# A change to a kernel

A Trainium2 kernel in Tile for eight cores. Each change is traced through the code before it is run; then its result is given, and at the end why.

## The inputs

From the reference program:

~~~python
kernel_name = 'mk_sandwich_d1_jaxref_r4_b998a3'
~~~

The reference program's inputs, by name, type and shape, before any split over the cores:

~~~text
L0_attn_x: bfloat16 [2, 2048, 256]
L0_attn_in_proj_W: bfloat16 [2048, 256]
L0_attn_in_proj_b: bfloat16 [2048]
L0_attn_conv_w: bfloat16 [512, 4]
L0_attn_conv_b: bfloat16 [512]
L0_attn_dyn_W: bfloat16 [96, 512]
L0_attn_dyn_b: bfloat16 [96]
L0_attn_dt_c: bfloat16 [32]
L0_attn_selB_W: bfloat16 [64, 512]
L0_attn_selC_W: bfloat16 [64, 512]
L0_attn_seldt_W: bfloat16 [32, 512]
L0_attn_beta_W: bfloat16 [32, 512]
L0_attn_beta_b: bfloat16 [32]
L0_attn_rg_W: bfloat16 [32, 512]
L0_attn_rg_b: bfloat16 [32]
L0_attn_ug_W: bfloat16 [32, 512]
L0_attn_ug_b: bfloat16 [32]
L0_attn_Q_W: bfloat16 [1024, 512]
L0_attn_out_W: bfloat16 [256, 512]
L0_attn_D: bfloat16 [512]
L0_attn_rms_w: bfloat16 [256]
L0_attn_gn_w: bfloat16 [512]
L0_attn_gn_b: bfloat16 [512]
L0_ffn_Wr: bfloat16 [256, 8]
L0_ffn_W1: bfloat16 [8, 256, 1024]
L0_ffn_b1: bfloat16 [8, 1024]
L0_ffn_W2: bfloat16 [8, 1024, 256]
L0_ffn_b2: bfloat16 [8, 256]
~~~

## The kernel

This version passes the check below. Parts that the changes do not touch are left out, as marked.

~~~python
import numpy as np
import concourse.bass as bass
import concourse.tile as tile
from concourse import mybir
F32 = mybir.dt.float32
BF = mybir.dt.bfloat16
U32 = mybir.dt.uint32
AF = mybir.ActivationFunctionType
OP = mybir.AluOpType
AX = mybir.AxisListType
P = 128
H = 32
GROUPS = [list(range(8))]
def input_shard_spec():
    return {}
def _bitrev7(i):
    return int(format(i, "07b")[::-1], 2)
def _tables():
    ident = np.eye(P, dtype=np.float32)
    perm = np.zeros((P, P), np.float32)
    for i in range(P):
        perm[i, _bitrev7(i)] = 1.0
# ... lines 23 to 27 left out
    import ml_dtypes
    constb = np.concatenate([ident, perm, -ident], axis=1).astype(ml_dtypes.bfloat16)
    h = np.arange(H, dtype=np.float32)
    rope = (np.float32(1.0) / np.power(np.float32(10000.0), h / np.float32(H))).astype(np.float32)
    per = np.zeros((8, P, 240), np.float32)
    for core in range(8):
        q, b = core % 4, core // 4
        t = (q * 512 + np.arange(512, dtype=np.float32)).reshape(P, 4)
        per[core, :, :128] = (t[:, :, None] * rope[None, None, :]).reshape(P, 128)
        per[core, :, 128] = 0.0 if q == 0 else 1.0
        per[core, :, 129 + q] = 1.0
        for r in range(8):
            per[core, :, 133 + r] = 1.0 if r // 4 == b else 0.0
        for r in range(8):
            per[core, :, 144 + r] = 1.0 if r // 4 == b and r % 4 < q else 0.0
        for k in range(3):
            if k >= q:
                per[core, :, 152 + 24 * k:152 + 24 * k + 4] = 1.0
                per[core, :, 152 + 24 * k + 16:152 + 24 * k + 20] = 1.0
    return constb, gavg, per
def kernel(tc, ins, outs):
    nc = tc.nc
    V, S, T, G = nc.vector, nc.scalar, nc.tensor, nc.gpsimd
    out = outs[0]
    A = {k[len("L0_attn_"):]: v for k, v in ins.items() if k.startswith("L0_attn_")}
    Ff = {k[len("L0_ffn_"):]: v for k, v in ins.items() if k.startswith("L0_ffn_")}
    constb_np, const_np, per_np = _tables()
    constb_d = nc.inline_tensor(constb_np, name="constb")
    const_d = nc.inline_tensor(const_np, name="constt")
    per_d = nc.inline_tensor(per_np.reshape(8 * P, 240), name="pert")
    def tt(o, a, b, op, eng=V):
        return eng.tensor_tensor(o, a, b, op)
    def bc(ap, axis, n):
        ap = ap.unsqueeze(axis)
        shp = list(ap.shape)
        shp[axis] = n
        return ap.broadcast_to(shp)
    from contextlib import ExitStack
    with ExitStack() as st:
        one = st.enter_context(tc.sbuf_pool(name="one", bufs=1))
# ... lines 68 to 70 left out
        ps = [pst_.enter_context(tc.psum_pool(name="ps", bufs=8))]
        def sb(shape, dt, name, pool=one, tag=None):
            return pool.tile(shape, dt, name=name, tag=tag or name)
        def pst(shape, dt, name="psb"):
            return ps[0].tile(shape, dt, name=name, tag="psb")
        def mm(o, l, r, first, last):
            T.matmul(o, l, r, start=first, stop=last)
        constb = sb([P, 384], BF, "constb")
        nc.scalar.dma_start(out=constb[:], in_=constb_d[:, :])
        cwn = sb([P, 4, 4], BF, "cwn")
        nc.scalar.dma_start(out=cwn[:], in_=A["conv_w"][:, :].rearrange("(p t) j -> p t j", t=4))
        wnat = sb([P, 12, 256], BF, "wnat", tag="a8")
        wnz = sb([P, 4, 256], BF, "wnz", tag="zs")
        def wload(q, g):
            q.dma_start(out=wnz[:] if g == 0 else wnat[:, 4 * g - 4:4 * g, :],
                        in_=A["in_proj_W"][512 * g:512 * g + 512, :].rearrange("(n p) k -> p n k", p=P))
        wload(nc.scalar, 3)
        pid = nc.sync.partition_id()
        ecn = sb([P, 1], F32, "ecn")
        V.memset(ecn[:], float(np.e))
        ngc = sb([P, 1], F32, "ngc")
        V.memset(ngc[:], -1.0)
        eps = sb([P, 2], F32, "eps")
        V.memset(eps[:, 0:1], 1e-11)
        V.memset(eps[:, 1:2], 1e-5)
        warm = sb([1, 1], F32, "warm")
        S.activation(warm[:], eps[0:1, 1:2], AF.Abs_reciprocal_sqrt)
        xf = A["x"].flatten_outer_dims() if hasattr(A["x"], "flatten_outer_dims") else A["x"][:, :, :].flatten_outer_dims()
        xs = sb([P, 4, 256], BF, "xs")
        nc.sync.dma_start(out=xs[:], in_=xf[bass.ds(pid * 512, 512), :].rearrange("(c r) d -> c r d", r=4))
        xh = sb([4, 256], BF, "xh")
        hoff = (pid * 512 + 4092) % 4096
        nc.sync.dma_start(out=xh[:], in_=xf[bass.ds(hoff, 4), :])
        bz = A["in_proj_b"]
        rmsn = sb([2, P], BF, "rmsn")
        parn = sb([P, 6, 4], BF, "parn")
        bkr = sb([1, 1024], BF, "bkr")
        NS = 352
        brow = sb([1, NS], BF, "brow")
        V.memset(brow[:], 0.0)
        dtrow = sb([1, 32], BF, "dtrow")
        nc.gpsimd.dma_start(out=rmsn[:], in_=A["rms_w"][:].rearrange("(k p) -> k p", p=P))
        for n, src in [(5, bz[1536:2048]), (0, A["conv_b"][:])]:
            nc.gpsimd.dma_start(out=parn[:, n, :], in_=src.rearrange("(p t) -> p t", t=4))
        nc.gpsimd.dma_start(out=bkr[:], in_=bz[512:1536].unsqueeze(0))
        nc.gpsimd.dma_start(out=brow[0:1, 0:32], in_=A["dyn_b"][0:32].unsqueeze(0))
        nc.gpsimd.dma_start(out=brow[0:1, 64:96], in_=A["beta_b"][:].unsqueeze(0))
        nc.gpsimd.dma_start(out=brow[0:1, 96:128], in_=A["rg_b"][:].unsqueeze(0))
        nc.gpsimd.dma_start(out=brow[0:1, 128:160], in_=A["ug_b"][:].unsqueeze(0))
        nc.gpsimd.dma_start(out=brow[0:1, 160:224], in_=A["dyn_b"][32:96].unsqueeze(0))
        nc.gpsimd.dma_start(out=dtrow[:], in_=A["dt_c"][:].unsqueeze(0))
        for n, src in [(4, bz[0:512]), (1, A["D"][:]), (2, A["gn_w"][:]), (3, A["gn_b"][:])]:
            nc.gpsimd.dma_start(out=parn[:, n, :], in_=src.rearrange("(p t) -> p t", t=4))
        wload(nc.sync, 1)
        wload(nc.sync, 2)
        per = sb([P, 240], F32, "per")
        nc.sync.dma_start(out=per[:], in_=per_d[bass.ds(pid * P, P), :])
        snat = sb([P, 3, 512], BF, "snat", tag="e4")
        row = 0
        for w, lo, hi in [("dyn_W", 0, 32), ("seldt_W", 0, 32), ("beta_W", 0, 32), ("rg_W", 0, 32),
                          ("ug_W", 0, 32), ("dyn_W", 32, 96), ("selB_W", 0, 32), ("selB_W", 32, 64), ("selC_W", 0, 64)]:
            n, o = row // 128, row % 128
            nc.sync.dma_start(out=snat[o:o + hi - lo, n, :], in_=A[w][lo:hi, :])
            row += hi - lo
        wload(nc.sync, 0)
        qnat = sb([P, 8, 512], BF, "qnat", tag="b8")
        for g in range(2):
            nc.sync.dma_start(out=qnat[:, 4 * g:4 * g + 4, :],
                              in_=A["Q_W"][512 * g:512 * g + 512, :].rearrange("(n p) k -> p n k", p=P))
        onat = sb([P, 2, 512], BF, "onat", tag="g2")
        nc.sync.dma_start(out=onat[:], in_=A["out_W"][:, :].rearrange("(n p) k -> p n k", p=P))
        gavg_t = sb([P, 128], F32, "gavg")
        nc.sync.dma_start(out=gavg_t[:], in_=const_d[:, :])
        gavg = gavg_t[:]
        wr = sb([P, 2, 8], BF, "wr")
        nc.sync.dma_start(out=wr[:], in_=Ff["Wr"][:, :].rearrange("(k p) e -> p k e", p=P))
        b1n = sb([64, 128], BF, "b1n")
        nc.sync.dma_start(out=b1n[:], in_=Ff["b1"][:, :].rearrange("e (f p) -> (e f) p", p=P))
        ident = constb[:, 0:128]
        perm = constb[:, 128:256]
        nident = constb[:, 256:384]
        ones_r = sb([1, P], BF, "ones_r")
        V.memset(ones_r[:], 1.0)
        ones_c = sb([P, 1], BF, "ones_c")
        V.memset(ones_c[:], 1.0)
        par = sb([P, 6, 4], F32, "par")
        PIX = {"cb": 0, "D": 1, "gw": 2, "gb": 3, "bz": 4, "bv": 5}
        rmsp = sb([P, 2], F32, "rmsp")
        def pc(nm, k):
            return par[:, PIX[nm], k:k + 1]
        WT = sb([P, 2, 4, 512], BF, "WT", tag="WT8")
        def wgroup(g):
            src = wnz[:] if g == 0 else wnat[:, g - 4:g, :]
            res = []
            for kk in range(2):
                p1 = pst([P, 4, 128], BF)
                for n in range(4):
                    T.transpose(p1[:, n, :], src[:, n, kk * 128:(kk + 1) * 128], ident)
                res.append(p1)
            return g, res
        def wevac(gr, engs):
            g, res = gr
            for kk in range(2):
                p1 = res[kk]
                if g in (0, 12):
                    gi = 0 if g == 0 else 3
                    engs[kk](WT[:, kk, gi, :].rearrange("p (t q) -> p q t", t=4),
                             p1[:].rearrange("p n (q t) -> p (n q) t", t=4))
                else:
                    h0 = 16 if g == 8 else 0
                    for i in range(2):
                        engs[kk](WT[:, kk, 1 + i, :].rearrange("p (d h) -> p h d", h=H)[:, h0:h0 + 16, :],
                                 p1[:].rearrange("p n (h d i) -> p i (n h) d", h=4, i=2)[:, i, :, :])
        def keep(rhs, n):
            pw = pst([P, 512], F32)
            for _ in range(n):
                mm(pw[:, 0:rhs.shape[-1]], ident, rhs, True, True)
        keep(constb[:], 3)
        p1 = pst([P, 2], BF)
        T.transpose(p1[:], rmsn[:], ident[0:2, 0:2])
        S.copy(rmsp[:], p1[:])
        cw = sb([P, 4, 4], F32, "cw")
        V.tensor_copy(cw[:], cwn[:])
        diag = sb([P, 4, 4, P], BF, "diag", tag="d4")
        for t in range(4):
            for j in range(4):
                if j == 3 or (j == 2 and t % 2 == 1):
                    S.activation(diag[:, j, t, :], ident, AF.Copy, scale=cw[:, t, j:j + 1])
                else:
                    V.tensor_scalar(diag[:, j, t, :], ident, cw[:, t, j:j + 1], None, OP.mult)
        w12 = wgroup(12)
        wevac(w12, (S.copy, S.copy))
        keep(constb[:], 4)
        V.tensor_copy(par[:, 5], parn[:, 5])
        V.tensor_copy(par[:, 0], parn[:, 0])
        st6 = sb([P, 4, 6], F32, "st6")
        mv = sb([P, 4, 2], F32, "mv")
        mvh = sb([4, 2], F32, "mvh")
        st6h = sb([4, 6], F32, "st6h")
        rs8 = sb([P, 2, 4], F32, "rs8")
        rsh = sb([4, 1], F32, "rsh")
        xn = sb([P, 4, 256], BF, "xn", tag="h2")
        xnh = sb([4, 256], BF, "xnh")
        def xnorm(r):
            V.tensor_scalar(xn[:, r, :], xs[:, r, :], mv[:, r, 0:1], rs8[:, 0, r:r + 1], OP.subtract, OP.mult)
        for r in range(4):
            V.bn_stats(st6[:, r, :], xs[:, r, :])
            V.bn_aggr(mv[:, r, :], st6[:, r, :])
            S.activation(rs8[:, 0, r:r + 1], mv[:, r, 1:2], AF.Abs_reciprocal_sqrt, bias=eps[:, 0:1], scale=1.0 + 1e-6)
            if r >= 2:
                xnorm(r - 2)
        V.bn_stats(st6h[:], xh[:])
        xnorm(2)
        xnorm(3)
        V.bn_aggr(mvh[:], st6h[:])
        S.activation(rsh[:], mvh[:, 1:2], AF.Abs_reciprocal_sqrt, bias=eps[0:4, 0:1], scale=1.0 + 1e-6)
        V.tensor_scalar(xnh[:], xh[:], mvh[:, 0:1], rsh[:], OP.subtract, OP.mult)
        S.activation(rs8[:, 1, :], mv[:, :, 1], AF.Abs_reciprocal_sqrt, bias=eps[:, 1:2])
        w4 = wgroup(4)
        w8 = wgroup(8)
        xnT = sb([P, 2, 512], BF, "xnT")
        for kk in range(2):
            p1 = pst([P, 512], BF)
            for r in range(4):
                T.transpose(p1[:, r * 128:(r + 1) * 128], xn[:, r, kk * 128:(kk + 1) * 128], ident)
            if kk == 0:
                S.activation(xnT[:, kk, :], p1[:], AF.Copy, scale=rmsp[:, kk:kk + 1])
            else:
                V.tensor_scalar(xnT[:, kk, :], p1[:], rmsp[:, kk:kk + 1], None, OP.mult)
        xhT = sb([P, 2, 4], BF, "xhT")
        p1 = pst([P, 2, 4], BF)
        for kk in range(2):
            T.transpose(p1[:, kk, :], xnh[:, kk * 128:(kk + 1) * 128], ident[0:4, 0:4])
        for kk in range(2):
            V.tensor_scalar(xhT[:, kk, :], p1[:, kk, :], rmsp[:, kk:kk + 1], None, OP.mult)
        S.activation(warm[:], eps[0:1, 1:2], AF.Silu)
        Vp = sb([P, 4, 7, 130], BF, "Vp", tag="v4")
        p2 = pst([P, 4, 4], F32)
        for t in range(4):
            for kk in range(2):
                mm(p2[:, t, :], WT[:, kk, 3, t * 128:(t + 1) * 128], xhT[:, kk, :], kk == 0, kk == 1)
        for t in range(4):
            V.tensor_scalar(Vp[:, t, 3:7, 0], p2[:, t, :], pc("bv", t), per[:, 128:129], OP.add, OP.mult)
        uT = sb([P, 4, 512], BF, "uT")
        for t in range(4):
            p1 = pst([P, 512], F32)
            for kk in range(2):
                mm(p1[:], WT[:, kk, 3, t * 128:(t + 1) * 128], xnT[:, kk, :], kk == 0, kk == 1)
            pv = p1[:].rearrange("p (r c) -> p r c", r=4)
            if t % 2 == 0:
                S.activation(Vp[:, t, 3:7, 1:129], pv, AF.Identity, bias=pc("bv", t))
            else:
                V.tensor_scalar(Vp[:, t, 3:7, 1:129], pv, pc("bv", t), None, OP.add)
            V.tensor_copy(Vp[:, t, 0:3, 1:129], Vp[:, t, 4:7, 0:128])
        sT = sb([P, 4, NS], BF, "sT")
        def sgroup(n, rows):
            p1 = pst([P, 4, 128], BF)
            for t in range(4):
                T.transpose(p1[:, t, 0:rows], snat[0:rows, n, t:512:4], ident[0:rows, 0:rows])
            S.copy(sT[:, :, n * 128:n * 128 + rows], p1[:, :, 0:rows])
        def conv(t):
            p1 = pst([P, 4, 128], F32)
            for j in range(4):
                mm(p1[:], diag[:, j, t, :], Vp[:, t, j:j + 4, 1:129], j == 0, j == 3)
            S.activation(uT[:, t, :], p1[:].rearrange("p r c -> p (r c)"), AF.Silu, bias=pc("cb", t))
        conv(0)
        sgroup(0, 128)
        conv(1)
        sgroup(1, 128)
        sgroup(2, 96)
        wevac(w4, (V.tensor_copy, V.tensor_copy))
        wevac(w8, (V.tensor_copy, V.tensor_copy))
        w0 = wgroup(0)
        wevac(w0, (V.tensor_copy, V.tensor_copy))
        bkc = sb([1, 2, 512], BF, "bkc")
        for i in range(2):
            G.tensor_copy(bkc[:, i, :].rearrange("o (d h) -> o h d", h=H), bkr[:].rearrange("o (h d i) -> o i h d", h=H, i=2)[:, i])
        Kt = sb([P, 2, 4, 512], BF, "Kt", tag="a8")
        def kproj(r):
            for i in range(2):
                p1 = pst([P, 512], F32)
                mm(p1[:], ones_r[:], bkc[:, i, :], True, False)
                for kk in range(2):
                    mm(p1[:], xnT[:, kk, r * 128:(r + 1) * 128], WT[:, kk, 1 + i, :], False, kk == 1)
                S.copy(Kt[:, i, r, :], p1[:])
        pdt = pst([P, H], F32)
        mm(pdt[:], ones_r[:], dtrow[:], True, True)
        dtc = sb([P, H], F32, "dtc")
        pst_.close()
        pst_ = st.enter_context(ExitStack())
        php = pst_.enter_context(tc.psum_pool(name="php", bufs=1))
        ps[0] = pst_.enter_context(tc.psum_pool(name="ps1", bufs=4))
        hps = php.tile([P, 4, 512], F32, name="hps", tag="hps")
        for r in range(4):
            mm(hps[:, r, 0:NS], ones_r[:], brow[:], True, False)
        for t in range(4):
            if t < 2:
                conv(t + 2)
            for r in range(4):
                mm(hps[:, r, 0:NS], uT[:, t, r * 128:(r + 1) * 128], sT[:, t, :], False, t == 3)
        ao = sb([P, 2, 4, H], F32, "ao")
        sdt = sb([P, 4, H], F32, "sdt")
        gts = sb([P, 4, 96], F32, "gts")
        hp2 = sb([P, 4, 128], F32, "hp2", tag="hp")
        S.activation(dtc[:], pdt[:], AF.Softplus)
        S.activation(ao[:, 0], hps[:, :, 0:32], AF.Softplus)
        S.activation(sdt[:], hps[:, :, 32:64], AF.Softplus)
        S.copy(hp2[:], hps[:, :, 224:352])
        S.activation(gts[:], hps[:, :, 64:160], AF.Tanh, scale=0.5)
        for r in range(4):
            kproj(r)
        ut = sb([P, 4, 512], BF, "ut", tag="u4")
        for r in range(4):
            p1 = pst([P, 512], BF)
            for t in range(4):
                T.transpose(p1[:, t * 128:(t + 1) * 128], uT[:, t, r * 128:(r + 1) * 128], ident)
            S.copy(ut[:, r, :].rearrange("p (a t h) -> p h a t", t=4, h=H), p1[:].rearrange("p (t h a) -> p h a t", t=4, h=H))
        big = sb([P, 16384], BF, "big", tag="big")
        S5 = big[:, 0:6144].rearrange("p (s r c) -> p s r c", s=3, r=4)
        YY = big[:, 6144:12288].rearrange("p (q i j c) -> p q i j c", q=2, i=2, j=3)
        L128 = big[:, 12288:15360].rearrange("p (i j c) -> p i j c", i=2, j=3)
        sa1 = big[:, 15360:16384].rearrange("p (i c) -> p i c", i=2)
        def hs(name, tag=None):
            return sb([P, 4, H], F32, "h_" + name, tag="h_" + (tag or name))
        G.tensor_scalar(gts[:], gts[:], 0.5, 0.5, OP.mult, OP.add)
        alpha = ao[:, 0]
        beta, rg, ug = gts[:, :, 0:32], gts[:, :, 32:64], gts[:, :, 64:96]
# ... lines 338 to 340 left out
        om = hs("om")
        tt(om[:], hps[:, :, 160:192], per[:, 0:128].rearrange("p (r h) -> p r h", r=4), OP.add)
        tt(ao[:, 1], hps[:, :, 192:224], om[:], OP.add)
        den = hs("den")
        V.scalar_tensor_tensor(den[:], ao[:, 1], -1.0, ao[:, 1], OP.mult, OP.max)
        V.scalar_tensor_tensor(den[:], den[:], 1e-4, alpha, OP.add, OP.add)
        V.reciprocal(den[:], den[:])
        dt = hs("dt")
        tt(dt[:], den[:], bc(dtc[:], 1, 4), OP.mult)
        tt(dt[:], dt[:], sdt[:], OP.add)
        aw = sb([P, 2, 4, H], F32, "aw")
        V.scalar_tensor_tensor(aw[:], ao[:], 0.5, bc(dt[:], 1, 2), OP.mult, OP.mult)
        sq = sb([P, 2, 4, H], F32, "sq")
        tt(sq[:], aw[:], aw[:], OP.mult)
        qq = hs("qq")
        V.scalar_tensor_tensor(qq[:], sq[:, 0], 1.0, sq[:, 1], OP.add, OP.add)
        det = hs("det")
        V.scalar_tensor_tensor(det[:], aw[:, 0], 2.0, qq[:], OP.mult, OP.add)
        num = sb([P, 2, 4, H], F32, "num")
        lam = hs("lam")
# ... lines 361 to 367 left out
        tt(bst[:, :, 2], b1_[:], sB[:, :, 1, :], OP.mult, G)
        G.tensor_scalar(num[:, 1], aw[:, 1], 2.0, None, OP.mult)
        G.tensor_scalar(num[:, 0], qq[:], -1.0, 2.0, OP.mult, OP.add)
        V.reciprocal(det[:], det[:])
        G.tensor_scalar(lam[:], aw[:, 0], -1.0, 1.0, OP.mult, OP.add)
        tt(lam[:], lam[:], lam[:], OP.mult, G)
        tt(lam[:], lam[:], sq[:, 1], OP.add, G)
        G.tensor_scalar(lam[:], lam[:], 1e-19, None, OP.max)
        a12 = sb([P, 2, 4, H], F32, "a12")
        tt(a12[:], num[:], bc(det[:], 1, 2), OP.mult)
        for a in (1, 0):
            tt(gcf[:, :, 3 * a:3 * a + 3, :], bst[:], bc(a12[:, a], 2, 3), OP.mult)
        S.copy(gcf[:, :, 8:10, :], a12[:].rearrange("p a r h -> p r a h"))
        tt(lam[:], lam[:], det[:], OP.mult, G)
        lnl = hs("lnl", "qq")
        S.activation(lnl[:], lam[:], AF.Ln)
        vp = hs("vp", "b0")
        vq = hs("vq", "b1")
        gv = hs("gv", "lam")
        gb = hs("gb", "den")
        tt(gb[:], beta, ug, OP.mult, G)
        tt(vp[:], lnl[:], rg, OP.mult, G)
        S.activation(vp[:], vp[:], AF.Exp)
        G.tensor_scalar(vp[:], vp[:], -1.0, 1.0, OP.mult, OP.add)
        G.tensor_scalar(vp[:], vp[:], 1e-6, None, OP.max)
        S.activation(vq[:], vp[:], AF.Abs_reciprocal_sqrt)
        tt(gb[:], vp[:], gb[:], OP.mult, G)
        tt(gv[:], gb[:], vq[:], OP.mult, G)
        tt(gcf[:, :, 6, :], gv[:], sB[:, :, 0, :], OP.mult, G)
        tt(gcf[:, :, 7, :], gv[:], sB[:, :, 1, :], OP.mult, G)
        tt(S5[:, 1], Kt[:, 0], Kt[:, 1], OP.mult)
        tt(S5[:, 0], Kt[:, 0], Kt[:, 0], OP.mult)
        for r in range(4):
            S.activation(S5[:, 2, r, :], Kt[:, 1, r, :], AF.Square)
        for i in range(2):
            for r in range(4):
                tt(Kt[:, i, r, :], Kt[:, i, r, :], ut[:, r, :], OP.mult, G)
        def cf(i):
            return bc(gcf[:, :, i, :], 2, 16)
        def v4(ap):
            return ap.rearrange("p r (d h) -> p r d h", h=H)
        X = sb([P, 2, 3, 4, 512], BF, "X", tag="s24")
        def leaf(s, c):
            t = scw.tile([P, 4, 512], BF, name="lf", tag="wk")
            tt(v4(t[:]), v4(S5[:, s]), cf(c), OP.mult)
            return t
        def msum(i, j, terms):
            for r in range(4):
                p1 = pst([P, 512], F32)
                for n, (l, x) in enumerate(terms):
                    rhs = bc(gcf[:, r, x, :], 1, 16) if isinstance(x, int) else x[:, r, :].rearrange("p (d h) -> p d h", h=H)
                    mm(p1[:].rearrange("p (d h) -> p d h", h=H), l, rhs, n == 0, n == len(terms) - 1)
                S.copy(X[:, i, j, r, :], p1[:])
        pst_.close()
        pst_ = st.enter_context(ExitStack())
        ps[0] = pst_.enter_context(tc.psum_pool(name="ps3", bufs=8))
        t3 = leaf(1, 4)
        t0 = leaf(0, 0)
        msum(0, 0, [(ident, 8), (ident, t3), (nident, t0)])
        t5 = leaf(2, 2)
        msum(1, 1, [(ident, 8), (nident, t3), (nident, t5)])
        t2 = leaf(1, 1)
        t1 = leaf(0, 3)
        msum(0, 1, [(ident, 9), (nident, t2), (nident, t1)])
        t4 = leaf(2, 5)
        msum(1, 0, [(ident, t4), (nident, t2), (nident, 9)])
        for i in range(2):
            tt(v4(X[:, i, 2]), v4(Kt[:, i]), cf(6 + i), OP.mult)
        cfq = sb([P, 2, 4, 512], BF, "cfq", tag="a8")
        for i in range(2):
            for r in range(4):
                G.tensor_copy(cfq[:, i, r, :].rearrange("p (h d) -> p h d", h=H), bc(sC[:, r, i, :], 2, 16))
        def cprod(x2, x1):
            ta = scw.tile([P, 2, 3, 512], BF, name="ca", tag="wk")
            tb = scw.tile([P, 2, 3, 512], BF, name="cb", tag="wk")
            tt(ta[:], bc(x2[:, :, 0, :], 2, 3), bc(x1[:, 0, :, :], 1, 2), OP.mult)
            tt(tb[:, :, 0:2], bc(x2[:, :, 1, :], 2, 2), bc(x1[:, 1, 0:2, :], 1, 2), OP.mult)
            tt(tb[:, :, 2], x2[:, :, 1, :], bc(x1[:, 1, 2, :], 1, 2), OP.mult)
            return ta, tb
        IJ = [(i, j) for j in range(3) for i in range(2)]
        Y1 = [YY[:, 0], YY[:, 1]]
        for p in range(2):
# ... lines 450 to 452 left out
            for i, j in IJ:
                p1 = acc[i, j] = pst([P, 512], F32)
                mm(p1[:], ident, ta[:, i, j, :], True, False)
                if j == 2:
                    mm(p1[:], ident, x2[:, i, 2, :], False, False)
            for i, j in IJ:
                mm(acc[i, j][:], ident, tb[:, i, j, :], False, True)
                (V.tensor_copy if p == 1 and i == 1 else S.copy)(Y1[p][:, i, j, :], acc[i, j][:])
        keep(Y1[1][:, 0, 0, :], 8)
        Ls = {128: L128}
        ta, tb = cprod(Y1[1], Y1[0])
        acc = {}
        for i, j in IJ:
            p1 = acc[i, j] = pst([P, 4, 128], F32)
            for t in range(4):
                sl = slice(t * 128, (t + 1) * 128)
                mm(p1[:, t, :], ta[:, i, j, sl], perm, t == 0, False)
                if j == 2:
                    mm(p1[:, t, :], Y1[1][:, i, 2, sl], perm, False, False)
        for i, j in IJ:
            p1 = acc[i, j]
            for t in range(4):
                mm(p1[:, t, :], tb[:, i, j, t * 128:(t + 1) * 128], perm, False, t == 3)
            (S.copy if i == 0 else V.tensor_copy)(Ls[128][:, i, j, :].rearrange("p (c t) -> p t c", t=4), p1[:])
        def combine(dst, x2, x1, n, dt):
            ta = scr.tile([P, 2, 3, n], dt, name="ca", tag="cl")
            tb = scr.tile([P, 2, 3, n], dt, name="cb", tag="cl")
            tt(ta[:], bc(x2[:, :, 0, :], 2, 3), bc(x1[:, 0, :, :], 1, 2), OP.mult)
            tt(tb[:], bc(x2[:, :, 1, :], 2, 3), bc(x1[:, 1, :, :], 1, 2), OP.mult)
            tt(ta[:, :, 2, :], ta[:, :, 2, :], x2[:, :, 2, :], OP.add)
            tt(dst, ta[:], tb[:], OP.add)
        n = 128
        while n > 1:
            m = n // 2
            dtp = BF if m > 16 else F32
            Ls[m] = sb([P, 2, 3, 4 * m], dtp, "L%d" % m)
            combine(Ls[m][:], Ls[n][:, :, :, 4 * m:8 * m], Ls[n][:, :, :, 0:4 * m], 4 * m, dtp)
            n = m
        every = sb([P, 8, 24], F32, "every")
        with tc.collective(replica_groups=GROUPS, shared_outs=[every[:]], sems=1) as cc:
            (recv,) = cc.sems
            cc.remote_dma_broadcast_einops(every[:], Ls[1][:].rearrange("p a b c -> p (a b c)"), remote_sem=recv, repeat="R p f -> S p R f")
            cc.wait_inc(recv, 16, acquire=[every[:]])
        QT = sb([P, 4, 2, 512], BF, "QT", tag="QT8")
        for t in range(4):
            for hf in range(2):
                p1 = pst([P, 4, 128], BF)
                for n in range(4):
                    T.transpose(p1[:, n, :], qnat[:, 4 * hf + n, t:512:4], ident)
                S.copy(QT[:, t, :, 256 * hf:256 * hf + 256].rearrange("p i (n q) -> p i n q", n=4),
                       p1[:].rearrange("p n (q i) -> p i n q", i=2))
        V.tensor_copy(par[:, 1:5], parn[:, 1:5])
        qt = sb([P, 2, 4, 512], BF, "qt", tag="b8")
        for r in range(4):
            for i in range(2):
                p1 = pst([P, 512], F32)
                for t in range(4):
                    mm(p1[:], uT[:, t, r * 128:(r + 1) * 128], QT[:, t, i, :], t == 0, t == 3)
                S.copy(qt[:, i, r, :], p1[:])
        zs = sb([P, 4, 512], BF, "zs")
        for t in range(4):
            p1 = pst([P, 512], F32)
            for kk in range(2):
                mm(p1[:], WT[:, kk, 0, t * 128:(t + 1) * 128], xnT[:, kk, :], kk == 0, kk == 1)
            S.activation(zs[:, t, :], p1[:], AF.Silu, bias=pc("bz", t))
        OWT = sb([P, 4, 256], BF, "OWT")
        for hf in range(2):
            p1 = pst([P, 4, 128], BF)
            for t in range(4):
                T.transpose(p1[:, t, :], onat[:, hf, t:512:4], ident)
            S.copy(OWT[:, :, hf * 128:(hf + 1) * 128], p1[:])
        Du = sb([P, 4, 512], BF, "Du", tag="d4")
        for t in range(4):
            G.tensor_scalar(Du[:, t, :], uT[:, t, :], pc("D", t), None, OP.mult)
        rsb = sb([P, 2, 4], BF, "rsb")
        rsl = sb([P, 4], F32, "rsl")
        G.tensor_copy(rsb[:, 0], rs8[:, 1])
        tt(rsl[:], rs8[:, 1], rsb[:, 0], OP.subtract, G)
        dgx = sb([P, 2, 4, P], BF, "dgx", tag="hp")
        for r in range(4):
            G.tensor_scalar(dgx[:, 0, r, :], ident, rs8[:, 1, r:r + 1], None, OP.mult)
            G.tensor_scalar(dgx[:, 1, r, :], ident, rsl[:, r:r + 1], None, OP.mult)
        for i in range(2):
# ... lines 536 to 542 left out
        def apply_small(dst, M, s, nn):
            pr = scr.tile([P, 3, 2, nn], F32, name="pr", tag="pr")
            V.tensor_copy(pr[:, 2], M[:, :, 2, :])
            tt(pr[:, 0:2], M[:, :, 0:2, :].rearrange("p i j n -> p j i n"), bc(s, 2, 2), OP.mult)
            with nc.allow_low_precision(reason="three-term sum rounded once"):
                V.tensor_reduce(dst, pr[:].rearrange("p k i n -> p i n k"), AX.X, OP.add)
# ... lines 549 to 554 left out
        def apply(dst, M, s, nn, dt):
            ta = scr.tile([P, 2, nn], dt, name="aa", tag="cl")
            tb = scr.tile([P, 2, nn], dt, name="ab", tag="cl")
            tt(ta[:], M[:, :, 0, :], bc(s[:, 0, :], 1, 2), OP.mult)
            tt(tb[:], M[:, :, 1, :], bc(s[:, 1, :], 1, 2), OP.mult)
            tt(ta[:], ta[:], M[:, :, 2, :], OP.add)
            tt(dst, ta[:], tb[:], OP.add)
# ... lines 562 to 575 left out
        def app(r, M, s):
            ta = scw.tile([P, 2, 512], BF, name="aa", tag="wk")
            tb = scw.tile([P, 2, 512], BF, name="ab", tag="wk")
# ... lines 579 to 588 left out
        def yprod(r):
            y = scw.tile([P, 2, 512], BF, name="yp", tag="wk")
            tt(y[:], qt[:, :, r, :], sn[:, r], OP.mult, G if r == 1 else V)
            yp[r] = y
# ... lines 593 to 646 left out
        for t in (0, 1, 2, 3):
            g1 = scw.tile([P, 512], BF, name="g1", tag="wk")
# ... lines 649 to 655 left out
        def ln_stats(src, tagn):
            s6 = scr.tile([P, 6], F32, name="s6", tag="s6" + tagn)
            m2 = scr.tile([P, 2], F32, name="m2", tag="m2" + tagn)
            V.bn_stats(s6[:], src)
            V.bn_aggr(m2[:], s6[:])
            rr = scr.tile([P, 1], F32, name="rr", tag="rr" + tagn)
            S.activation(rr[:], m2[:, 1:2], AF.Abs_reciprocal_sqrt, bias=eps[:, 1:2])
            return m2, rr
# ... lines 664 to 666 left out
        def ln_coef(src, tagn):
            m2, rr = ln_stats(src, tagn)
            nb = scr.tile([P, 1], F32, name="nb", tag="nb" + tagn)
            V.scalar_tensor_tensor(nb[:], m2[:, 0:1], -1.0, rr[:], OP.mult, OP.mult)
            return rr, nb
        off = sb([P, 4], F32, "off")
        def lna(r):
            m2, rr = ln_stats(ops_[r], "a%d" % r)
            V.scalar_tensor_tensor(x2[:, r, :], ops_[r], rr[:], xs[:, r, :], OP.mult, OP.add)
            tt(off[:, r:r + 1], m2[:, 0:1], rr[:], OP.mult, G)
        def lnb(r):
            rr, nb = ln_coef(x2[:, r, :], "b%d" % r)
            S.activation(xl2[:, r, :], x2[:, r, :], AF.Identity, scale=rr[:], bias=nb[:])
# ... lines 680 to 697 left out
        for kk in range(2):
            V.tensor_scalar(pool_s[:, kk:kk + 1], pq[kk][:], 1.0 / 2048.0, None, OP.mult)
        pl = pst([P, 8], F32)
        for kk in range(2):
# ... lines 702 to 710 left out
        for kk in range(2):
# ... lines 712 to 717 left out
        p1 = pst([P, 64], BF)
# ... lines 719 to 744 left out
        for k in range(2):
# ... lines 746 to 750 left out
            w = scw.tile([P, 8, 256], BF, name="W2r", tag="wk")
# ... lines 752 to 760 left out
        ps[0] = st.enter_context(tc.psum_pool(name="ps2", bufs=4))
        pacc = st.enter_context(tc.psum_pool(name="pacc", bufs=1))
        yo = [pacc.tile([P, 512], F32, name="yo%d" % r, tag="yo%d" % r)[:, 0:256] for r in range(4)]
        done = [0, 0, 0, 0]
        def second(r, upto):
            while done[r] < upto:
                k, f = divmod(done[r], 8)
                mm(yo[r], hT[:, k, f, r * 128:(r + 1) * 128], W2s[:, k, f, :], False, done[r] == 15)
                done[r] += 1
# ... lines 770 to 785 left out
        eo = [sb([P, 8, 256], BF, "eo%d" % r, tag=tg) for r, tg in enumerate(("u4", "v4", "zs", "b8"))]
        of = out[:, :, :].flatten_outer_dims().rearrange("(R c r) d -> c R r d", R=8, r=4)
        with tc.collective(replica_groups=GROUPS, shared_outs=[e[:] for e in eo], sems=4) as cc:
            for r in range(4):
                second(r, 16)
                m2, rr = ln_stats(yo[r], "c%d" % r)
                nb = scr.tile([P, 1], F32, name="nb", tag="nbc%d" % r)
                V.scalar_tensor_tensor(nb[:], m2[:, 0:1], rr[:], off[:, r:r + 1], OP.mult, OP.add)
                at = scr.tile([P, 256], F32, name="at", tag="cl")
# ... lines 795 to 803 left out
~~~

## The check

Each version is built for the chip and then run in the instruction-level simulator with its race detector on. The run must end, and the outputs must be finite and agree with the reference within bounds. A version can fail by a data race, a semaphore race, a deadlock, NaN or inf, wrong values, a read of memory that it has not written, or a refusal by the build. The simulator fills memory that was never written with NaN and refuses most reads of bytes that still belong to an earlier tile. Tile gives a tile its slot at its first write; tiles of one tag take their slots in the order in which the code first writes them, while other ready work may be reordered; a deadlock over slots is found when the kernel is built.

## Change 1, to the kernel above

~~~diff
--- before.py
+++ after.py
@@ -45,9 +45,19 @@
                 per[core, :, 152 + 24 * k:152 + 24 * k + 4] = 1.0
                 per[core, :, 152 + 24 * k + 16:152 + 24 * k + 20] = 1.0
     return constb, gavg, per
+class _InOrder:
+    def __init__(self, tc, eng):
+        self.tc, self.eng, self.on = tc, eng, True
+    def __getattr__(self, name):
+        f = getattr(self.eng, name)
+        if not self.on:
+            return f
+        def call(*a, **k):
+            return self.tc.keep_in_program_order(f(*a, **k))
+        return call
 def kernel(tc, ins, outs):
     nc = tc.nc
-    V, S, T, G = nc.vector, nc.scalar, nc.tensor, nc.gpsimd
+    V, S, T, G = (_InOrder(tc, e) for e in (nc.vector, nc.scalar, nc.tensor, nc.gpsimd))
     out = outs[0]
     A = {k[len("L0_attn_"):]: v for k, v in ins.items() if k.startswith("L0_attn_")}
     Ff = {k[len("L0_ffn_"):]: v for k, v in ins.items() if k.startswith("L0_ffn_")}
@@ -84,7 +94,6 @@
         def wload(q, g):
             q.dma_start(out=wnz[:] if g == 0 else wnat[:, 4 * g - 4:4 * g, :],
                         in_=A["in_proj_W"][512 * g:512 * g + 512, :].rearrange("(n p) k -> p n k", p=P))
-        wload(nc.scalar, 3)
         pid = nc.sync.partition_id()
         ecn = sb([P, 1], F32, "ecn")
         V.memset(ecn[:], float(np.e))
@@ -121,6 +130,7 @@
         nc.gpsimd.dma_start(out=dtrow[:], in_=A["dt_c"][:].unsqueeze(0))
         for n, src in [(4, bz[0:512]), (1, A["D"][:]), (2, A["gn_w"][:]), (3, A["gn_b"][:])]:
             nc.gpsimd.dma_start(out=parn[:, n, :], in_=src.rearrange("(p t) -> p t", t=4))
+        wload(nc.sync, 3)
         wload(nc.sync, 1)
         wload(nc.sync, 2)
         per = sb([P, 240], F32, "per")
@@ -171,6 +181,8 @@
         def wevac(gr, engs):
             g, res = gr
             for kk in range(2):
+                if engs[kk] is None:
+                    continue
                 p1 = res[kk]
                 if g in (0, 12):
                     gi = 0 if g == 0 else 3
@@ -186,9 +198,6 @@
             for _ in range(n):
                 mm(pw[:, 0:rhs.shape[-1]], ident, rhs, True, True)
         keep(constb[:], 3)
-        p1 = pst([P, 2], BF)
-        T.transpose(p1[:], rmsn[:], ident[0:2, 0:2])
-        S.copy(rmsp[:], p1[:])
         cw = sb([P, 4, 4], F32, "cw")
         V.tensor_copy(cw[:], cwn[:])
         diag = sb([P, 4, 4, P], BF, "diag", tag="d4")
@@ -198,11 +207,10 @@
                     S.activation(diag[:, j, t, :], ident, AF.Copy, scale=cw[:, t, j:j + 1])
                 else:
                     V.tensor_scalar(diag[:, j, t, :], ident, cw[:, t, j:j + 1], None, OP.mult)
-        w12 = wgroup(12)
-        wevac(w12, (S.copy, S.copy))
-        keep(constb[:], 4)
-        V.tensor_copy(par[:, 5], parn[:, 5])
-        V.tensor_copy(par[:, 0], parn[:, 0])
+        p1 = pst([P, 2], BF)
+        T.transpose(p1[:], rmsn[:], ident[0:2, 0:2])
+        S.copy(rmsp[:], p1[:])
+        keep(constb[:], 2)
         st6 = sb([P, 4, 6], F32, "st6")
         mv = sb([P, 4, 2], F32, "mv")
         mvh = sb([4, 2], F32, "mvh")
@@ -211,81 +219,107 @@
         rsh = sb([4, 1], F32, "rsh")
         xn = sb([P, 4, 256], BF, "xn", tag="h2")
         xnh = sb([4, 256], BF, "xnh")
-        def xnorm(r):
-            V.tensor_scalar(xn[:, r, :], xs[:, r, :], mv[:, r, 0:1], rs8[:, 0, r:r + 1], OP.subtract, OP.mult)
-        for r in range(4):
+        half = sb([P, 1], F32, "half")
+        V.memset(half[:], -0.5)
+        w12 = wgroup(12)
+        xnT = sb([P, 2, 512], BF, "xnT")
+        def stats(r):
             V.bn_stats(st6[:, r, :], xs[:, r, :])
             V.bn_aggr(mv[:, r, :], st6[:, r, :])
             S.activation(rs8[:, 0, r:r + 1], mv[:, r, 1:2], AF.Abs_reciprocal_sqrt, bias=eps[:, 0:1], scale=1.0 + 1e-6)
-            if r >= 2:
-                xnorm(r - 2)
+        def xnorm(r):
+            V.tensor_scalar(xn[:, r, :], xs[:, r, :], mv[:, r, 0:1], rs8[:, 0, r:r + 1], OP.subtract, OP.mult)
+        stats(0)
+        stats(1)
+        xnorm(0)
+        wevac(w12, (S.copy, None))
+        stats(2)
+        xnorm(1)
+        wevac(w12, (None, S.copy))
+        stats(3)
+        w4 = wgroup(4)
+        xnorm(2)
+        px = [pst([P, 512], BF) for _ in range(2)]
+        def xtr(r):
+            for kk in range(2):
+                T.transpose(px[kk][:, r * 128:(r + 1) * 128], xn[:, r, kk * 128:(kk + 1) * 128], ident)
+        keep(constb[:], 2)
+        xtr(0)
+        xtr(1)
+        xtr(2)
+        wevac(w4, (S.copy, None))
+        xnorm(3)
+        xtr(3)
         V.bn_stats(st6h[:], xh[:])
-        xnorm(2)
-        xnorm(3)
         V.bn_aggr(mvh[:], st6h[:])
-        S.activation(rsh[:], mvh[:, 1:2], AF.Abs_reciprocal_sqrt, bias=eps[0:4, 0:1], scale=1.0 + 1e-6)
-        V.tensor_scalar(xnh[:], xh[:], mvh[:, 0:1], rsh[:], OP.subtract, OP.mult)
-        S.activation(rs8[:, 1, :], mv[:, :, 1], AF.Abs_reciprocal_sqrt, bias=eps[:, 1:2])
-        w4 = wgroup(4)
+        G.tensor_scalar(rsh[:], mvh[:, 1:2], 1.0 + 1e-6, 1e-11, OP.mult, OP.add)
+        tt(rsh[:], rsh[:], half[0:4], OP.pow, G)
+        G.tensor_scalar(xnh[:], xh[:], mvh[:, 0:1], rsh[:], OP.subtract, OP.mult)
         w8 = wgroup(8)
-        xnT = sb([P, 2, 512], BF, "xnT")
-        for kk in range(2):
-            p1 = pst([P, 512], BF)
-            for r in range(4):
-                T.transpose(p1[:, r * 128:(r + 1) * 128], xn[:, r, kk * 128:(kk + 1) * 128], ident)
-            if kk == 0:
-                S.activation(xnT[:, kk, :], p1[:], AF.Copy, scale=rmsp[:, kk:kk + 1])
-            else:
-                V.tensor_scalar(xnT[:, kk, :], p1[:], rmsp[:, kk:kk + 1], None, OP.mult)
-        xhT = sb([P, 2, 4], BF, "xhT")
-        p1 = pst([P, 2, 4], BF)
-        for kk in range(2):
-            T.transpose(p1[:, kk, :], xnh[:, kk * 128:(kk + 1) * 128], ident[0:4, 0:4])
-        for kk in range(2):
-            V.tensor_scalar(xhT[:, kk, :], p1[:, kk, :], rmsp[:, kk:kk + 1], None, OP.mult)
+        S.activation(xnT[:, 0, :], px[0][:], AF.Copy, scale=rmsp[:, 0:1])
+        V.tensor_scalar(xnT[:, 1, :], px[1][:], rmsp[:, 1:2], None, OP.mult)
+        V.tensor_copy(par[:, 5], parn[:, 5])
+        V.tensor_copy(par[:, 0], parn[:, 0])
+        wevac(w4, (None, V.tensor_copy))
         S.activation(warm[:], eps[0:1, 1:2], AF.Silu)
         Vp = sb([P, 4, 7, 130], BF, "Vp", tag="v4")
+        uT = sb([P, 4, 512], BF, "uT")
+        xhT = sb([P, 2, 4], BF, "xhT")
+        def vproj(t, eng):
+            p1 = pst([P, 512], F32)
+            for kk in range(2):
+                mm(p1[:], WT[:, kk, 3, t * 128:(t + 1) * 128], xnT[:, kk, :], kk == 0, kk == 1)
+            pv = p1[:].rearrange("p (r c) -> p r c", r=4)
+            if eng is S:
+                S.activation(Vp[:, t, 3:7, 1:129], pv, AF.Identity, bias=pc("bv", t))
+            else:
+                V.tensor_scalar(Vp[:, t, 3:7, 1:129], pv, pc("bv", t), None, OP.add)
+        def vshift(t):
+            V.tensor_copy(Vp[:, t, 0:3, 1:129], Vp[:, t, 4:7, 0:128])
+        vproj(0, V)
+        vproj(1, S)
+        p3 = pst([P, 2, 4], BF)
+        for kk in range(2):
+            T.transpose(p3[:, kk, :], xnh[:, kk * 128:(kk + 1) * 128], ident[0:4, 0:4])
+        wevac(w8, (S.copy, None))
+        for kk in range(2):
+            V.tensor_scalar(xhT[:, kk, :], p3[:, kk, :], rmsp[:, kk:kk + 1], None, OP.mult)
+        vproj(2, V)
+        vproj(3, S)
         p2 = pst([P, 4, 4], F32)
         for t in range(4):
             for kk in range(2):
                 mm(p2[:, t, :], WT[:, kk, 3, t * 128:(t + 1) * 128], xhT[:, kk, :], kk == 0, kk == 1)
+        ph = sb([P, 4, 4], F32, "ph")
+        tt(ph[:], p2[:], bc(par[:, 5], 2, 4), OP.add)
+        V.tensor_scalar(Vp[:, :, 3:7, 0], ph[:], per[:, 128:129], None, OP.mult)
         for t in range(4):
-            V.tensor_scalar(Vp[:, t, 3:7, 0], p2[:, t, :], pc("bv", t), per[:, 128:129], OP.add, OP.mult)
-        uT = sb([P, 4, 512], BF, "uT")
-        for t in range(4):
-            p1 = pst([P, 512], F32)
-            for kk in range(2):
-                mm(p1[:], WT[:, kk, 3, t * 128:(t + 1) * 128], xnT[:, kk, :], kk == 0, kk == 1)
-            pv = p1[:].rearrange("p (r c) -> p r c", r=4)
-            if t % 2 == 0:
-                S.activation(Vp[:, t, 3:7, 1:129], pv, AF.Identity, bias=pc("bv", t))
-            else:
-                V.tensor_scalar(Vp[:, t, 3:7, 1:129], pv, pc("bv", t), None, OP.add)
-            V.tensor_copy(Vp[:, t, 0:3, 1:129], Vp[:, t, 4:7, 0:128])
+            vshift(t)
         sT = sb([P, 4, NS], BF, "sT")
         def sgroup(n, rows):
             p1 = pst([P, 4, 128], BF)
             for t in range(4):
                 T.transpose(p1[:, t, 0:rows], snat[0:rows, n, t:512:4], ident[0:rows, 0:rows])
-            S.copy(sT[:, :, n * 128:n * 128 + rows], p1[:, :, 0:rows])
+            V.tensor_copy(sT[:, :, n * 128:n * 128 + rows], p1[:, :, 0:rows])
         def conv(t):
             p1 = pst([P, 4, 128], F32)
             for j in range(4):
                 mm(p1[:], diag[:, j, t, :], Vp[:, t, j:j + 4, 1:129], j == 0, j == 3)
             S.activation(uT[:, t, :], p1[:].rearrange("p r c -> p (r c)"), AF.Silu, bias=pc("cb", t))
+        sgroup(0, 128)
+        wevac(w8, (None, S.copy))
         conv(0)
-        sgroup(0, 128)
-        conv(1)
         sgroup(1, 128)
         sgroup(2, 96)
-        wevac(w4, (V.tensor_copy, V.tensor_copy))
-        wevac(w8, (V.tensor_copy, V.tensor_copy))
-        w0 = wgroup(0)
-        wevac(w0, (V.tensor_copy, V.tensor_copy))
+        conv(1)
         bkc = sb([1, 2, 512], BF, "bkc")
         for i in range(2):
             G.tensor_copy(bkc[:, i, :].rearrange("o (d h) -> o h d", h=H), bkr[:].rearrange("o (h d i) -> o i h d", h=H, i=2)[:, i])
+        G.tensor_scalar(rs8[:, 1, :], mv[:, :, 1], 1e-5, None, OP.add)
+        tt(rs8[:, 1, :], rs8[:, 1, :], half[:].broadcast_to([P, 4]), OP.pow, G)
         Kt = sb([P, 2, 4, 512], BF, "Kt", tag="a8")
+        big = sb([P, 16384], BF, "big", tag="big")
+        S5 = big[:, 0:6144].rearrange("p (s r c) -> p s r c", s=3, r=4)
         def kproj(r):
             for i in range(2):
                 p1 = pst([P, 512], F32)
@@ -293,8 +327,7 @@
                 for kk in range(2):
                     mm(p1[:], xnT[:, kk, r * 128:(r + 1) * 128], WT[:, kk, 1 + i, :], False, kk == 1)
                 S.copy(Kt[:, i, r, :], p1[:])
-        pdt = pst([P, H], F32)
-        mm(pdt[:], ones_r[:], dtrow[:], True, True)
+            S.activation(S5[:, 2, r, :], Kt[:, 1, r, :], AF.Square)
         dtc = sb([P, H], F32, "dtc")
         pst_.close()
         pst_ = st.enter_context(ExitStack())
@@ -308,6 +341,8 @@
                 conv(t + 2)
             for r in range(4):
                 mm(hps[:, r, 0:NS], uT[:, t, r * 128:(r + 1) * 128], sT[:, t, :], False, t == 3)
+        pdt = pst([P, H], F32)
+        mm(pdt[:], ones_r[:], dtrow[:], True, True)
         ao = sb([P, 2, 4, H], F32, "ao")
         sdt = sb([P, 4, H], F32, "sdt")
         gts = sb([P, 4, 96], F32, "gts")
@@ -316,17 +351,10 @@
         S.activation(ao[:, 0], hps[:, :, 0:32], AF.Softplus)
         S.activation(sdt[:], hps[:, :, 32:64], AF.Softplus)
         S.copy(hp2[:], hps[:, :, 224:352])
+        kproj(0)
         S.activation(gts[:], hps[:, :, 64:160], AF.Tanh, scale=0.5)
-        for r in range(4):
+        for r in range(1, 4):
             kproj(r)
-        ut = sb([P, 4, 512], BF, "ut", tag="u4")
-        for r in range(4):
-            p1 = pst([P, 512], BF)
-            for t in range(4):
-                T.transpose(p1[:, t * 128:(t + 1) * 128], uT[:, t, r * 128:(r + 1) * 128], ident)
-            S.copy(ut[:, r, :].rearrange("p (a t h) -> p h a t", t=4, h=H), p1[:].rearrange("p (t h a) -> p h a t", t=4, h=H))
-        big = sb([P, 16384], BF, "big", tag="big")
-        S5 = big[:, 0:6144].rearrange("p (s r c) -> p s r c", s=3, r=4)
         YY = big[:, 6144:12288].rearrange("p (q i j c) -> p q i j c", q=2, i=2, j=3)
         L128 = big[:, 12288:15360].rearrange("p (i j c) -> p i j c", i=2, j=3)
         sa1 = big[:, 15360:16384].rearrange("p (i c) -> p i c", i=2)
@@ -379,6 +407,14 @@
             tt(gcf[:, :, 3 * a:3 * a + 3, :], bst[:], bc(a12[:, a], 2, 3), OP.mult)
         S.copy(gcf[:, :, 8:10, :], a12[:].rearrange("p a r h -> p r a h"))
         tt(lam[:], lam[:], det[:], OP.mult, G)
+        ut = sb([P, 4, 512], BF, "ut", tag="u4")
+        for r in range(4):
+            p1 = pst([P, 512], BF)
+            for t in range(4):
+                T.transpose(p1[:, t * 128:(t + 1) * 128], uT[:, t, r * 128:(r + 1) * 128], ident)
+            S.copy(ut[:, r, :].rearrange("p (a t h) -> p h a t", t=4, h=H), p1[:].rearrange("p (t h a) -> p h a t", t=4, h=H))
+        def kut(r):
+            tt(Kt[:, 0, r, :], Kt[:, 0, r, :], ut[:, r, :], OP.mult, G)
         lnl = hs("lnl", "qq")
         S.activation(lnl[:], lam[:], AF.Ln)
         vp = hs("vp", "b0")
@@ -386,22 +422,21 @@
         gv = hs("gv", "lam")
         gb = hs("gb", "den")
         tt(gb[:], beta, ug, OP.mult, G)
+        tt(S5[:, 1], Kt[:, 0], Kt[:, 1], OP.mult)
+        tt(S5[:, 0], Kt[:, 0], Kt[:, 0], OP.mult)
         tt(vp[:], lnl[:], rg, OP.mult, G)
         S.activation(vp[:], vp[:], AF.Exp)
+        kut(0)
         G.tensor_scalar(vp[:], vp[:], -1.0, 1.0, OP.mult, OP.add)
         G.tensor_scalar(vp[:], vp[:], 1e-6, None, OP.max)
         S.activation(vq[:], vp[:], AF.Abs_reciprocal_sqrt)
         tt(gb[:], vp[:], gb[:], OP.mult, G)
+        kut(1)
         tt(gv[:], gb[:], vq[:], OP.mult, G)
         tt(gcf[:, :, 6, :], gv[:], sB[:, :, 0, :], OP.mult, G)
         tt(gcf[:, :, 7, :], gv[:], sB[:, :, 1, :], OP.mult, G)
-        tt(S5[:, 1], Kt[:, 0], Kt[:, 1], OP.mult)
-        tt(S5[:, 0], Kt[:, 0], Kt[:, 0], OP.mult)
-        for r in range(4):
-            S.activation(S5[:, 2, r, :], Kt[:, 1, r, :], AF.Square)
-        for i in range(2):
-            for r in range(4):
-                tt(Kt[:, i, r, :], Kt[:, i, r, :], ut[:, r, :], OP.mult, G)
+        kut(2)
+        kut(3)
         def cf(i):
             return bc(gcf[:, :, i, :], 2, 16)
         def v4(ap):
@@ -431,8 +466,11 @@
         msum(0, 1, [(ident, 9), (nident, t2), (nident, t1)])
         t4 = leaf(2, 5)
         msum(1, 0, [(ident, t4), (nident, t2), (nident, 9)])
-        for i in range(2):
+        tt(Kt[:, 1], Kt[:, 1], ut[:], OP.mult)
+        for i in (1, 0):
             tt(v4(X[:, i, 2]), v4(Kt[:, i]), cf(6 + i), OP.mult)
+        for e in (V, S, T, G):
+            e.on = False
         cfq = sb([P, 2, 4, 512], BF, "cfq", tag="a8")
         for i in range(2):
             for r in range(4):
@@ -493,6 +531,7 @@
             (recv,) = cc.sems
             cc.remote_dma_broadcast_einops(every[:], Ls[1][:].rearrange("p a b c -> p (a b c)"), remote_sem=recv, repeat="R p f -> S p R f")
             cc.wait_inc(recv, 16, acquire=[every[:]])
+        wevac(wgroup(0), (S.copy, S.copy))
         QT = sb([P, 4, 2, 512], BF, "QT", tag="QT8")
         for t in range(4):
             for hf in range(2):
~~~

### Trace

1. Hunks in order.
 - `_InOrder` wraps V, S, T, G; each call passes through `keep_in_program_order` until `on` is False.
 - `wload(…, 3)` moves from the scalar queue to sync (`wnat[:, 8:12]`, tag a8).
 - `wevac` skips a `None` engine; the `rmsp` transpose and `w12` move; `half` (-0.5) is new.
 - Norm section: `stats`/`xnorm`/`xtr` are interleaved with w12, w4, w8; `px` is two PSUM tiles; the halo rsqrt becomes a GpSimd `pow`.
 - V projection: `vproj`, `p3`, `ph`, `vshift`; `sgroup` evacuates on V; `rs8[:, 1]` goes to GpSimd; `wgroup(0)` leaves.
 - `big`/`S5` are declared earlier and Square moves into `kproj`; `pdt` moves into pool ps1.
 - `ut` moves later; `kut` scales `Kt[:, 0]`; `Kt[:, 1]` is scaled on V after the msums.
 - Order is switched off before `cfq`; `wevac(wgroup(0), …)` follows the first collective.

2. The wrapper. The generator yields four objects, which the four names take. `tt(..., eng=V)` holds the wrapper, so `self.on` is read at each call, and `eng is S` compares wrappers. What `keep_in_program_order` does inside is not printed; its name is taken as one chain per engine. Data edges point backwards in the text, so chains in text order close no cycle on their own. Only a slot wait could point forwards: a first write needing a tile whose last reader comes later. That is counted next.

3. PSUM tag "psb", 8 slots, in first-write order: keep, rmsn, keep, w12a, w12b, w4a, w4b, keep, px0, px1, w8a, w8b, vproj0, vproj1, p3, vproj2, vproj3, p2, sgroup0, conv0, sgroup1, sgroup2, conv1. `px` is created before the keep but first written by `xtr(0)`, hence after it.
 - With strict rotation over 8: px0 takes keep's slot 0; w8a takes slot 2 (keep); w8b takes slot 3 (w12a, copied by S after `xnorm(0)`).
 - Middle: vproj0 needs w12b, copied before `stats(3)`; vproj1 needs w4a, copied by S before `xnorm(3)`; p3 needs w4b, copied by V before the Silu warm-up.
 - vproj3 and p2 need px0 and px1, read by the two `xnT` writes. sgroup0 needs w8a, copied right after p3's transposes. conv0 needs w8b, whose `wevac(w8, (None, S.copy))` stands before `conv(0)`.
 - Last: sgroup1 needs vproj0, evacuated by V; sgroup2 vproj1, by S; conv1 p3, read by the `xhT` writes. Every release precedes its taker in the text, and a free-slot allocator is looser, so no cycle forms.

4. Pool ps1, 4 slots beside four banks of `hps`: 8 banks. conv2, conv3, pdt, then kproj tiles. Does `pdt` wait on something behind it? It takes the third slot, and its reader, the `dtc` Softplus, is the next S operation after the conv Silus. kproj's first tile takes the fourth; the next takes conv2's, read by its Silu. The `ut` transposes take kproj slots freed by the S copies. The old pool's last readers (conv1's Silu, `sgroup(2)`'s copy) precede the `hps` writes, so closing blocks nothing.

5. Evacuation coverage. `wevac(w12, (S.copy, None))` and its mate write `WT[:, 0, 3]` and `WT[:, 1, 3]`, both before `vproj(0, V)`. w4 writes h 0:16 and w8 h 16:32 for both i and both kk, all before `kproj`. `WT[:, :, 0]` is read only at the `zs` projection among the printed lines, and `wevac(wgroup(0), …)` now precedes that.

6. `wnz` holds tag "zs" longer. `zs` is first written at its Silu, later in the text than `wgroup(0)`, and that Silu depends on WT from that very evacuation, so the slot wait looks backwards. `wnat` (a8) is last read by `wgroup(8)`, before `Kt` takes the slot.

7. Norm values. Old halo: 1/sqrt(var·(1+1e-6)+1e-11). New: `mult` by 1+1e-6, `add` 1e-11, then `pow` with `half[0:4]` = -0.5: the same quantity. `rs8[:, 1]` adds 1e-5 and takes the same power; the base is positive, so no NaN. Operands are fp32 in SBUF, [4,1] against [4,1] and [P,4] against a broadcast [P,4]; GpSimd touches no PSUM here. Whether GpSimd takes `pow` in a tensor-tensor form the Trainium skill does not say. The memset of `half` comes earlier in the text.

8. Do consecutive GpSimd instructions expose stale bytes? The Trainium skill's GPSIMD page warns that cores are unsynchronised when an instruction reads partitions written by another core. Both chains read the same partitions they wrote, and Tile adds waits for tracked dependencies.

9. xn to xnT. `xtr(3)` follows `xnorm(3)`. Each px tile is [P,512] bf16, 1 KiB, one bank; unit-step 128-column transposes land in place. PSUM's bit clearing does not matter, as transposes overwrite. The reads come after all four transposes. `rmsp` is copied well before.

10. Halo. `bc(par[:, 5], 2, 4)` is [P,4,4] with the value of t repeated, equal to `pc("bv", t)`; multiplying by `per[:, 128:129]` restores the old pair of operations in the old order. `ph` is fp32. `Vp[:, :, 3:7, 0]` is [P,4,4]. Does the shift read column 0 before this? `vshift` stands after it, and columns 1:129 come from `vproj`. Conv rows 0 to 6, columns 1 to 128, are all written. The four p2 groups share a bank, but each closes at kk=1 before the next `start`, so clearing the bits loses no sum.

11. Kt in-place products. Square in `kproj` reads unscaled `Kt[:, 1, r]`, and `S5[:, 1]`, `S5[:, 0]` stand before `kut(0)`. Does anything read `Kt[:, 1]` expecting it scaled sooner? The printed readers are `S5` (unscaled wanted) and `X[:, i, 2]`; the V product `Kt[:, 1] * ut[:]`, [P,4,512] each, precedes the latter. All four `kut(r)` precede `X[:, 0, 2]`. Sums are unchanged.

12. SBUF and leaf tags. `big` is the same tile, taken earlier; `S5[:, 2]` has bytes disjoint from `YY` and `L128`. Growth is `half` and `ph`, a few dozen bytes. Leaves under ordered V: live sets are t3,t0 then t3,t5 then t2,t1 then t2,t4; each later first write needs only releases by earlier msums, so two slots suffice. The "wk" count is left out, but two tiles t3 and t0 were already needed together.

13. After `e.on = False`, `wgroup(0)` runs in ps3 with two tiles read by S immediately; same-tag first writes keep text order, so it neither overtakes nor starves the accumulators. Order being off removes edges only; data waits stay.

14. Weighing. No slot wait points forwards, no moved read precedes its writer, and values are unchanged. The riskiest new access is `kut` overwriting `Kt[:, 0]`, closed by `tt(S5[:, 0], Kt[:, 0], Kt[:, 0], OP.mult)` standing before it with a tracked dependency. Remaining doubt rests on the GpSimd `pow` and the unseen ordering call. The forecast is a pass.

Verdict before the run: it passes the check (chance of passing: 82 in 100).

### Result

The version passed the check.

## Why change 1 passed

A near version deadlocked:

~~~text
concourse.bass_interp.DeadlockException: Deadlock detected!
Tile Du_1014 (needed by I-1015, InstTensorScalarPtr from kernel.py::565) is waiting for a slot of tag 'd4' of pool 'one' (bufs=1); all of that tag's slots are held by diag_187.
If the tiles on a line above must be live at the same time, raise bufs= for their tag or give some of them another tag.
Core 0, ins I-381, BassTilePoolBoundary (release boundary of pool ps) from kernel.py::334 deadlocked waiting for instruction I-425, InstActivation from kernel.py::56 to complete in instruction I-381
[cut]
~~~

From that version to this one:

~~~diff
--- before.py
+++ after.py
@@ -329,6 +329,4 @@
                 S.copy(Kt[:, i, r, :], p1[:])
             S.activation(S5[:, 2, r, :], Kt[:, 1, r, :], AF.Square)
-        pdt = pst([P, H], F32)
-        mm(pdt[:], ones_r[:], dtrow[:], True, True)
         dtc = sb([P, H], F32, "dtc")
         pst_.close()
@@ -344,4 +342,6 @@
             for r in range(4):
                 mm(hps[:, r, 0:NS], uT[:, t, r * 128:(r + 1) * 128], sT[:, t, :], False, t == 3)
+        pdt = pst([P, H], F32)
+        mm(pdt[:], ones_r[:], dtrow[:], True, True)
         ao = sb([P, 2, 4, H], F32, "ao")
         sdt = sb([P, 4, H], F32, "sdt")
~~~

The easiest break is at the first `pst_.close()`, with the engines held in program order. A pool's release boundary waits for every reader of its tiles, and by default tiles of a next pool on the same bytes, as `php` and `ps1` are here, wait for that boundary.

In the near version `pdt` was allocated before the close, in pool `ps`. Its reader, `S.activation(dtc[:], pdt[:], AF.Softplus)`, stands after the `conv(t + 2)` calls. Those calls put their results in pool `ps1`, and their Silus precede that Softplus on ScalarE. So the boundary waited for the Softplus, the Softplus for the Silus, and the Silus for convolutions that needed the boundary.

The message names the boundary "release boundary of pool ps" waiting on InstActivation I-425. Line 56 is only the wrapper's call, but this Softplus is the one ScalarE instruction written after the close that reads a `ps` tile, and moving `pdt` alone removed the deadlock. `Du` waiting on `diag_187` is likely a consequence, since the blocked convolutions still read `diag`.

Here `pdt = pst([P, H], F32)` comes after the close, so every reader of `ps` tiles precedes it in the text. The starting kernel had the early `pdt` too, but without `keep_in_program_order`: its Softplus could run ahead of the Silus. The rule comes from the message together with the code's order.

The trace in hindsight. The forecast was right. Step 4 decided it: `pdt` is the third tile of `ps1`, its Softplus follows the conv Silus, and the readers of the old pool all precede the `hps` writes. Step 2 is false in "Only a slot wait could point forwards": the near run shows a pool's release boundary can wait for a later reader too. Step 14 ranked `kut` riskiest, whereas the near run broke at the boundary. The slot rotation of step 3 recounts correctly. Step 12 does not need the left-out count of "wk" slots: `msum(0, 0)` reads `t3` and `t0` together, so there are at least two, and two are enough where a new leaf may take whichever slot is free. The pass settles, for the build and the simulator, that GpSimd `pow` and the ordering call are accepted; the chip was not run.

To carry over. When a change keeps engines in program order, check at each pool close that no tile of the closing pool has a reader placed, on its engine, behind work that needs the next pool.
